# A change to a kernel

A Trainium2 kernel in raw Bass. Each change is traced through the code before it is run; then its result is given, and at the end why.

## The inputs

The reference program's inputs, by name, type and shape:

~~~text
x: float32 [12500, 64]
src: int32 [400000]
dst: int32 [400000]
edge_attr_64: float32 [400000, 64]
edge_type_8: int32 [400000]
node_type_4: int32 [12500]
L0_gnn_W1: float32 [128, 64]
L0_gnn_b1: float32 [64]
L0_gnn_W2: float32 [64, 64]
L0_gnn_b2: float32 [64]
L1_gnn_u: float32 [128, 64]
L1_gnn_W1: float32 [192, 64]
L1_gnn_b1: float32 [64]
L1_gnn_W2: float32 [64, 64]
L1_gnn_b2: float32 [64]
L2_gnn_W_gc: float32 [64, 3]
L2_gnn_b_gc: float32 [1, 3]
L2_gnn_W_lin: float32 [64, 64]
L2_gnn_b_lin: float32 [64]
L3_gnn_Wk: float32 [4, 64, 64]
L3_gnn_Wq: float32 [4, 64, 64]
L3_gnn_Wv: float32 [4, 64, 64]
L3_gnn_Wa: float32 [4, 64, 64]
L3_gnn_rel_att: float32 [4, 8, 16, 16]
L3_gnn_rel_msg: float32 [4, 8, 16, 16]
L3_gnn_rel_pri: float32 [4, 8]
~~~

## The kernel

This version passes the check below. Parts that the changes do not touch are left out, as marked.

~~~python
from contextlib import ExitStack
import concourse.bass as bass
from concourse import mybir
P = 128
SUB = 5
KS = 5
COLS = SUB * KS
F = 64
NB = 7
H, HD, ET, NTY = 4, 16, 8, 4
HR = HD + 1
ROW3 = H * (HR + 1)
# ... lines 13 to 40 left out
def gnn_program(nc, x, src, dst, attr, etype, ntype, w, out):
# ... lines 42 to 49 left out
    NBAT = NT // NB
# ... lines 51 to 70 left out
    with ExitStack() as ctx, ExitStack() as ctx_a, ExitStack() as ctx_e, ExitStack() as ctx_b, ExitStack() as ctx_p, ExitStack() as ctx_0, ExitStack() as ctx_1, ExitStack() as ctx_2:
        def sb(name, shape, dt=F32, stack=ctx):
            return stack.enter_context(nc.sbuf_tensor(name, shape, dt))
        def sem(name):
            return ctx.enter_context(nc.semaphore(name))
        pair = [ctx.enter_context(nc.psum_tensor(f"pair{i}", [P, 1024], F32)) for i in range(2)]
        bank = [ctx.enter_context(nc.psum_tensor(f"bank{i}", [P, 512], F32)) for i in range(4)]
# ... lines 78 to 87 left out
        zero_bf = sb("zero_bf", [P, P], BF16)
        iota_i = sb("iota_i", [P, P], I32)
        iota_bf = sb("iota_bf", [P, P], BF16)
        up_bf = sb("up_bf", [P, P], BF16)
# ... lines 92 to 247 left out
        d_q, d_pr, d_ar, d_mp, d_m, d_dm, d_ex, d_wm, d_ta, d_acc, d_st = [
            sem("d_" + n) for n in ("side", "prod", "score", "open", "max", "diff", "exp", "wmsg",
                                    "decay", "acc", "staged")]
# ... lines 251 to 257 left out
        n_use, n_v, n_s, n_rt, n_m, n_ev = [{c: sem(f"n{c}_{n}") for c in "123"} for n in
# ... lines 259 to 337 left out
        def _(sp):
# ... lines 339 to 465 left out
        def _(pool):
# ... lines 467 to 568 left out
        def _(act):
# ... lines 570 to 572 left out
            def products(b, i):
                act.wait_ge(l_tr, b + 1)
                stage_x(b + 1)
                act.activation(xTs[i][:, 0:4, :], pair[0][0:F, 0:512].rearrange("p (c n) -> p c n", c=4),
                               ACT.Copy).then_inc(l_ev, 1)
                act.activation(xTs[i][:, 4:NB, :], pair[0][0:F, 512:512 + (NB - 4) * P]
# ... lines 579 to 581 left out
                act.activation(bst[i][:], pair[1][:, 0:NB * P].rearrange("p (c n) -> p c n", n=P)[:, :, F:2 * F],
# ... lines 583 to 634 left out
            def node_columns(c, m):
                for i, n, source in ((0, 4, 0), (4, NB - 4, 512)):
                    act.activation(cT[0:m, i:i + n, :], pair[0][0:m, source:source + n * P].rearrange(
                        "p (c n) -> p c n", c=n), ACT.Copy).then_inc(n_ev[c], 1)
            def hidden1(b):
                act.wait_ge(n_m["1"], hidden_made(b))
                for i, n, source in ((0, 4, 0), (4, NB - 4, 512)):
                    act.activation(hTn[0:F, i:i + n, :], pair[1][0:F, source:source + n * P].rearrange(
# ... lines 643 to 683 left out
            def evac_rows(n):
                for hb in range(2):
                    act.wait_ge(tp4, n * 2 + (hb + 1))
                    if hb == 0:
                        act.wait_ge(t_o[n % 2], 16 * (n // 2) + 16)
                    act.activation(trow[n % 2][:, :, hb * F:(hb + 1) * F],
                                   pair[1][:, 512 * hb:512 * hb + 512].rearrange("p (e f) -> p e f", e=ET),
                                   ACT.Copy).then_inc(ta3, 1)
            columns2(0)
            root("2", 0, 4)
            columns2(1)
            evac_xm(0)
            evac_kv(0)
            for n in range(NT):
                b, j = n // NB, n % NB
                if n + 1 < NT:
                    evac_xm(n + 1)
                evac_rows(n)
                if n + 1 < NT:
                    evac_kv(n + 1)
                if j == 1 and b + 1 < NBAT:
                    root("2", b + 1, 4)
                if j == 2 and b + 2 < NBAT:
                    columns2(b + 2)
            stage("d", d_st, t_idx, 0, 0, True)
            def phase_d(t, tp, first):
                for k in range(KS):
                    n = t * KS + k
                    q = (tp + k) % 2
                    act.wait_ge(d_dm, n * 2 + 2)
                    if not (first and k < 2):
                        act.wait_ge(d_acc, n - 1)
                    act.activation(al[q][:], dm[q][:, 0, :, :], ACT.Exp).then_inc(d_ex, 1)
                    act.activation(wm[q][:, :, :, HD], dm[q][:, 1, :, :], ACT.Exp).then_inc(d_ex, 1)
                    if k == 2:
                        if not first:
                            act.wait_ge(d_acc, t * KS)
                        stage("d", d_st, t_idx, t + 1, 1 - tp, True)
            each_iteration(act, phase_d)
            act.wait_ge(k_sc, 1)
            act.activation(fullT[0:H * HR, :, :], fullT[0:H * HR, :, :], ACT.Exp).then_inc(k_ev, 1)
            act.wait_ge(k_sc, 2)
            act.activation(hw[:, 1:3], hw[:, 1:3], ACT.Exp).then_inc(k_ev, 1)
            def columns3(b):
                act.wait_ge(n_m["3"], b * 2 + 1)
                for i, n in ((0, 4), (4, NB - 4)):
                    act.activation(cT[0:F, i:i + n, :], bank[i // 4][0:F, 0:n * P].rearrange("p (c n) -> p c n", c=n),
                                   ACT.Copy).then_inc(n_ev["3"], 1)
            columns3(0)
            for b in range(NBAT):
                if b + 1 < NBAT:
                    columns3(b + 1)
                root("3", b, 4)
        @block.tensor
        def _(pe):
            def transposes(dst_pair, source, m):
                pe.nop(nofuse=True)
                for i in range(NB):
                    last = pe.transpose(dst_pair[0:m, i * P:(i + 1) * P], source[:, i, 0:m], ident[:])
                return last
            pe.wait_ge(cst_v, 3)
            pe.wait_ge(pre, 5)
            def weights():
                pe.wait_ge(wprep, 2)
                for e in range(ET):
                    last = pe.matmul(bank[0][0:F, e * F:(e + 1) * F], rat[:, e, :], rat[:, e, :], start=True, stop=True)
                last.then_inc(prep_m, 1)
                pe.matmul(bank[1][0:F, 0:1], w1u_1[:], u_col[:], start=True, stop=True).then_inc(prep_m, 1)
                pe.wait_ge(wprep, 3)
                for o in range(0, NC, 512):
                    n = min(512, NC - o)
                    last = pe.matmul(pair[0][:, o:o + n], ones[0:1, :], joins[0:1, 0, o:o + n], start=True, stop=True)
                last.then_inc(prep_m, 1)
                pe.wait_ge(wprep, 5)
            def x_products(b, i):
                pe.wait_ge(l_ev, b * 2 + 2)
                pe.wait_ge(l_a, b + 1)
                for c in range(NB):
                    last = pe.matmul(pair[1][:, c * P:(c + 1) * P], xTs[i][:, c, :],
                                     w_ab[:].rearrange("p a f -> p (a f)"), start=True, stop=True)
                last.then_inc(l_mm, 1)
            def products(b, i):
                if isinstance(b, int) and b == 0:
                    weights()
                pe.wait_ge(l_st, b + 1)
                transposes(pair[0], xst, F).then_inc(l_tr, 1)
                x_products(b, i)
            hist = bank[2][:, 0:NT]
            pe.matmul(hist, zero_bf[:], zero_bf[:, 0:NT], start=True, stop=False, skip_group_check=True)
            acc = bank[3][:, 0:SUB * NT]
            flat = lambda v: v.rearrange("p s h -> p (s h)")
            for s in range(SUB):
                counts = bank[1][0:GRP * HIS, s * (GRP * LOS):(s + 1) * (GRP * LOS)]
                for c in range(CL // CHUNK):
                    n = s * (CL // CHUNK) + c
                    pe.wait_ge(a_cnt, 2 * n + 2)
                    for g in range(0, CHUNK, GRP):
                        last = pe.matmul(counts, of_hi[n % 2][:, g:g + GRP, :].rearrange("p c h -> p (c h)"),
                                         of_lo[n % 2][:, g:g + GRP, :].rearrange("p c h -> p (c h)"),
                                         start=c == 0 and g == 0, stop=c == CL // CHUNK - 1 and g == CHUNK - GRP)
                    last.then_inc(a_ctm, 1)
            pe.wait_ge(a_cnt, 2 * SUB * (CL // CHUNK) + 1)
            pe.matmul(bank[0][:, 0:SUB * NT].rearrange("p (s h) -> p s h", s=SUB), ones[0:GRP * HIS, :],
                      by_h[:, :, 0:NT], start=True, stop=True).then_inc(a_sum, 1)
            pe.wait_ge(a_base, 1)
            pe.matmul(acc, ones[0:1, :], flat(base[0:1]), start=True, stop=False, skip_group_check=True
                      ).then_inc(a_init, 1)
            def phase_a(t, tp, first):
                for k in range(KS):
                    n, q = t * KS + k, (tp + k) % 2
                    pe.wait_ge(a_oh, n + 1)
                    pe.matmul(acc, up_bf[:], flat(oh_s[q][:]), start=False, stop=False, skip_group_check=True
                              ).then_inc(a_pos, 1)
                    pe.wait_ge(a_od, n * 2 + 2)
                    for s in range(SUB):
                        last = pe.matmul(hist, oh_lo[q][:, s, :], oh_hi[q][:, s, :], start=False, stop=False,
                                         skip_group_check=True)
                    last.then_inc(a_red, 1)
                    pe.wait_ge(a_prod, n + 1)
                    pe.matmul(acc, lo_bf[:], flat(oh_s[q][:]), start=False, stop=False, skip_group_check=True
                              ).then_inc(a_adv, 1)
            with_products(pe, phase_a, products)
            pe.matmul(hist, zero_bf[:], zero_bf[:, 0:NT], start=False, stop=True,
                      skip_group_check=True).then_inc(a_hist, 1)
            pe.wait_ge(a_pre, 1)
            pe.matmul(bank[0][:, 0:NT], upper[:], deg[:], start=True, stop=True)
            pe.matmul(bank[1][:, 0:NT], ones[:], deg[:], start=True, stop=True).then_inc(a_hist, 1)
            pe.wait_ge(a_end, 1)
            pe.transpose(bank[2][0:NT, 0:P], ends[:, 3, :], ident[:]).then_inc(a_hist, 1)
            pe.wait_ge(a_end, 2)
            for o in range(0, NPAIR, 512):
                n = min(512, NPAIR - o)
                last = pe.matmul(pair[0][:, o:o + n], ones[0:NT, :], past[:, o:o + n], start=True, stop=True)
            last.then_inc(a_hist, 1)
            pe.wait_ge(a_done, 1)
            def rows_T(t, tp, k, early):
                q = (tp + k) % 2
                n = t * KS + k
                pe.wait_ge(b_u, n + 1)
                if not early:
                    pe.wait_ge(b_h, n * 2 - 2)
                pe.nop(nofuse=True)
                for i in range(2):
                    pe.transpose(bank[q][:, i * P:(i + 1) * P],
                                 ub[q][:, 2 * i:2 * i + 2, :].rearrange("p s f -> p (s f)"), ident[:])
                pe.transpose(bank[q][0:F, 2 * P:3 * P], ub[q][:, 4, :], ident[:]).then_inc(b_tr, 1)
            def messages(t, tp, k, early):
                q = (tp + k) % 2
                n = t * KS + k
                pe.wait_ge(b_h, n * 2 + 2)
                if not early:
                    pe.wait_ge(b_s, n - 1)
                o = bank[2 + q]
                for i in range(2):
                    pe.matmul(o[:, i * P:(i + 1) * P], hT[q][:, i, :], w2_0[:].rearrange("p a f -> p (a f)"),
                              start=True, stop=True)
                pe.matmul(o[:, 2 * P:2 * P + F], hT[q][0:F, 2, :], w2_0[0:F, 0, :], start=True, stop=True
                          ).then_inc(b_msg, 1)
            def bucket_sums(j, i, early):
                pe.wait_ge(p_oh, j + 1)
                if not early:
                    pe.wait_ge(p_ac, j - 1)
                for s in range(SUB):
                    last = pe.matmul(pair[i % 2][:, 0:AGW], ohb[i % 2][:, s, :], blk[i][:, s, 0:AGW],
                                     start=(s == 0), stop=(s == SUB - 1))
                last.then_inc(p_mm, 1)
            def phase_b(t, tp, first):
                for k in range(KS):
                    rows_T(t, tp, k, first and k < 2)
                    if k:
                        messages(t, tp, k - 1, first and k - 1 < 2)
                    elif not first:
                        messages(t - 1, 1 - tp, KS - 1, False)
                    for i in SPREAD[k]:
                        bucket_sums(t * PER + i, i, first and i < 2)
            each_iteration(pe, phase_b)
            messages(T - 1, 0, KS - 1, False)
            def carry(n, width, parts):
                pe.wait_ge(k_tl, n + 1)
                for j in range(parts):
                    for s in range(SUB):
                        last = pe.transpose(pair[j][0:width, s * P:(s + 1) * P], tails[:, s, j, 0:width], ident[:])
                last.then_inc(k_tr, 1)
                pe.wait_ge(k_fu, n + 1)
                for j in range(parts):
                    into = carT[0:width, j, 0:NC].rearrange("w (p s) -> w s p", s=SUB)
                    for s in range(SUB):
                        last = pe.transpose(bank[j][:, s * width:(s + 1) * width], into[:, s, :],
                                            ident[0:width, 0:width])
                last.then_inc(k_tb, 1)
            carry(0, F, 1)
            def columns1(b):
                pe.wait_ge(n_v["1"], b + 1)
                transposes(pair[0], comb[b % 3], 2 * F).then_inc(n_m["1"], 1)
            columns1(0)
            for b in range(NBAT):
                pe.wait_ge(n_ev["1"], columns_done(b))
                for i, n in ((0, 4), (4, NB - 4)):
                    last = pe.matmul(pair[1][0:F, i * P:(i + n) * P], w1_1[:],
                                     cT[:, i:i + n, :].rearrange("p c n -> p (c n)"), start=True, stop=True)
                last.then_inc(n_m["1"], 1)
                if b + 1 < NBAT:
                    columns1(b + 1)
                pe.wait_ge(n_ev["1"], hidden_done(b))
                for i in range(NB):
                    last = pe.matmul(bank[0][:, i * F:(i + 1) * F], hTn[:, i, :], w2_1[:], start=True, stop=True)
                last.then_inc(n_m["1"], 1)
            carry(1, F, 1)
            def columns2(b):
                pe.wait_ge(n_v["2"], b + 1)
                if b:
                    pe.wait_ge(n_ev["2"], 2 * b)
                transposes(pair[0], ya[b % 3], F).then_inc(n_m["2"], 1)
            def products2(b):
                pe.wait_ge(n_ev["2"], 2 * b + 2)
                if b:
                    pe.wait_ge(n_s["2"], b)
                for i in range(NB):
                    last = pe.matmul(bank[2][:, i * (F + 3):(i + 1) * (F + 3)], cT[0:F, i, :], w_2[:],
                                     start=True, stop=True)
                last.then_inc(n_m["2"], 1)
            def xm_T(n):
                pe.wait_ge(tv, n // NB + 1)
                if n >= 2:
                    pe.wait_ge(ta1, n - 1)
                pe.nop(nofuse=True)
                for a in range(2):
                    last = pe.transpose(bank[0][:, (2 * (n % 2) + a) * P:(2 * (n % 2) + a + 1) * P],
                                        xm[n // NB % 2][:, n % NB, 2 * a:2 * a + 2, :].rearrange("p a f -> p (a f)"), ident[:])
                last.then_inc(tp1, 1)
            def project(n):
                pe.wait_ge(ta1, n + 1)
                if n >= 2:
                    pe.wait_ge(ta2, n - 1)
                for a in range(2):
                    pe.matmul(bank[1][:, n % 2 * P:n % 2 * P + P], w_kvq[:, a, 0:2 * F], xmT[n % 2][:, a, :],
                              start=(a == 0), stop=(a == 1))
                if n % NB == 0 and n:
                    pe.wait_ge(tq, n // NB)
                for a in range(2):
                    last = pe.matmul(bank[3][:, n % NB * F:n % NB * F + F], xmT[n % 2][:, a, :],
                                     w_kvq[:, a, 2 * F:3 * F], start=(a == 0), stop=(a == 1))
                last.then_inc(tp2, 1)
            def typed_rows(n):
                pe.wait_ge(ta2, n + 1)
                pe.wait_ge(ta3, n * 2 + 2)
                pe.nop(nofuse=True)
                for g in range(2):
                    rows_ = slice(g * F, (g + 1) * F)
                    pe.matmul(pair[1][:, g * 512:(g + 1) * 512], kvT[n % 2][rows_, :],
                              w_rel[rows_].rearrange("p e f -> p (e f)"), start=True, stop=True).then_inc(tp4, 1)
            for b in range(2):
                columns2(b)
                products2(b)
            xm_T(0)
            project(0)
            for n in range(NT):
                b, j = n // NB, n % NB
                if n + 1 < NT:
                    xm_T(n + 1)
                typed_rows(n)
                if n + 1 < NT:
                    project(n + 1)
                if b + 2 < NBAT:
                    if j == 1:
                        columns2(b + 2)
                    if j == 4:
                        products2(b + 2)
            carry(2, H * HR, 2)
            for b in range(NBAT):
                pe.wait_ge(n_v["3"], b + 1)
                pe.nop(nofuse=True)
                for i in range(NB):
                    last = pe.transpose(bank[i // 4][0:F, i % 4 * P:(i % 4 + 1) * P], ya[b % 3][:, i, :], ident[:])
                last.then_inc(n_m["3"], 1)
                pe.wait_ge(n_ev["3"], b * 2 + 2)
                if b:
                    pe.wait_ge(tv, NBAT + b)
                for i in range(NB):
                    o = pair[1][:, i * 256:(i + 1) * 256] if i < 4 else pair[0][:, (i - 4) * 256:(i - 3) * 256]
                    last = pe.matmul(o, cT[0:F, i, :], w_a3[:].rearrange("p a f -> p (a f)"),
                                     start=True, stop=True)
                last.then_inc(n_m["3"], 1)
        @block.vector
        def _(v):
            TT = v.tensor_tensor
            TS = v.tensor_scalar
            tokens = iter(range(20))
            def token():
                i = next(tokens)
                return v.memset(marks[:, i:i + 1], 0.0)
            v.memset(zeros[:], 0.0).then_inc(zeroed, 1)
            v.memset(x_sb[:, NT - 1:NT + NB, :], 0.0).then_inc(zeroed, 1)
            v.memset(w_rel[:], 0.0).then_inc(zeroed, 1)
            v.memset(w2_0[:], 0.0).then_inc(zeroed, 1)
            v.memset(src_i[:, :, CL:CL + KS], 0).then_inc(zeroed, 1)
            v.memset(t_idx[:, :, CL:CL + KS], 0).then_inc(zeroed, 1)
            v.memset(cont[:, :, CL:CL + KS], 0.0).then_inc(zeroed, 1)
            v.memset(cont[:, :, 0:1], 0.0).then_inc(zeroed, 1)
            v.memset(nt_i[:], 0).then_inc(zeroed, 1)
            for sems in (r_out, t_o, l_out):
                for q in sems:
                    token().then_inc(q, 16)
            token().then_inc(ta3, 2)
            token().then_inc(l_a, 1)
            v.memset(ones[:], 1.0).then_inc(cst_v, 1)
            for i in range(2):
                v.memset(at[i][:, :, :, F:F + 1], 1.0).then_inc(pre, 1)
            v.memset(zero_bf[:], 0.0).then_inc(pre, 1)
            v.memset(eps_c[:], LN_EPS).then_inc(pre, 1)
            v.memset(nmask[:, :, NT:NT + 1], 0.0).then_inc(pre, 1)
            v.memset(before_i[:, 0:1], -1).then_inc(zeroed, 1)
            v.wait_ge(pre, 5)
            link = Link(v, ch_pre, 0)
            v.wait_ge(cst_p, 7)
            v.tensor_copy(idn_bf[:], ident[:]).then_inc(cst_v, 1)
            v.tensor_copy(iota_bf[:], iota_i[:]).then_inc(cst_v, 1)
            link(v.tensor_copy(hcol[:], iota_i[:]))
            link(v.tensor_copy(up_bf[:], upper[:]))
            link(TS(lo_bf[:], upper[:], -1.0, 1.0, ALU.mult, ALU.add))
            v.wait_ge(zeroed, ZR)
            v.wait_ge(src_in, 16)
            def part(parts, ids_, *ops):
                link(TS(part_i[:], ids_[:, :, 0:CL], *ops))
                link(v.tensor_copy(parts[:, :, 0:CL], part_i[:]))
            for parts in (s_hb, d_hi, d_lo):
                link(v.memset(parts[:, :, CL:CL + KS], 0))
            part(d_hi, src_i, 10, None, ALU.logical_shift_right)
            part(d_lo, src_i, 7, LOS - 1, ALU.logical_shift_right, ALU.bitwise_and)
            part(s_hb, src_i, 7, None, ALU.logical_shift_right)
            for s in range(SUB):
                for c in range(CL // CHUNK):
                    n, cols_ = s * (CL // CHUNK) + c, slice(c * CHUNK, (c + 1) * CHUNK)
                    if n >= 2:
                        v.wait_ge(a_ctm, n - 1)
                    TT(of_hi[n % 2][:], spread_mid(iota_bf[:, 0:HIS], CHUNK), spread(d_hi[:, s, cols_], HIS), ALU.is_equal
                       ).then_inc(a_cnt, 1)
                    TT(of_lo[n % 2][:], spread_mid(iota_bf[:, 0:LOS], CHUNK), spread(d_lo[:, s, cols_], LOS), ALU.is_equal
                       ).then_inc(a_cnt, 1)
            v.wait_ge(a_ctm, SUB * (CL // CHUNK))
            v.wait_ge(cst_c, 4 + GRP)
            for s in range(SUB):
                link(TT(joint[:, s], bank[1][0:GRP * HIS, s * (GRP * LOS):(s + 1) * (GRP * LOS)]
                        .rearrange("p (c l) -> p c l", c=GRP), spread(own_c[:], LOS), ALU.mult))
            link(v.tensor_reduce(by_lo[:], joint[:].rearrange("p s c l -> p s l c"), AX, ALU.add))
            for s in range(SUB):
                link(TT(by_h[:, s].rearrange("p (h l) -> p h l", h=HIS), spread_mid(by_lo[:, s], HIS), spread(own_h[:], LOS),
                        ALU.mult))
            token().then_inc(a_cnt, 1)
            v.wait_ge(ids_in, 32)
            part(d_hi, dst_i, 7, None, ALU.logical_shift_right)
            v.wait_ge(a_sum, 1)
            link(v.tensor_copy(cntp[:], bank[0][:, 0:SUB * NT].rearrange("p (s h) -> p s h", s=SUB)))
            link(v.tensor_reduce(ends[:, 0, :], cntp[:].rearrange("p s h -> p h s"), AX, ALU.add))
            v.tensor_tensor_scan(ends[:, 1, :], ones[:, 0:NT], ends[:, 0, :], 0.0, ALU.mult, ALU.add).then_inc(ch_pre, 1)
            link.n += 1
            v.wait_ge(ch_pre, link.n)
            link(TT(base[:, 0, :], ends[:, 1, :], ends[:, 0, :], ALU.subtract))
            for s in range(1, SUB):
                link(TT(base[:, s, :], base[:, s - 1, :], cntp[:, s - 1, :], ALU.add))
            token().then_inc(a_base, 1)
            link(TS(part_i[:], dst_i[:], 127, None, ALU.bitwise_and))
            v.tensor_copy(d_lo[:, :, 0:CL], part_i[:]).then_inc(prep, 1)
            def heads_of_chains():
                v.wait_ge(ids_in, 32)
                link(TT(cont[:, :, 1:CL], dst_i[:, :, 1:CL], dst_i[:, :, 0:CL - 1], ALU.is_equal))
# ... lines 1050 to 1060 left out
            def weights():
# ... lines 1062 to 1081 left out
                link(v.tensor_copy(fj[:], pair[0][:, 0:NC]))
                TS(fjp[:], fj[:], 1.0, FAR, ALU.subtract, ALU.mult).then_inc(wprep, 1)
            def side_rows(b, i):
# ... lines 1085 to 1087 left out
                TT(side[:, bass.ds(b * NB, NB), :],
                   pair[1][:, 0:NB * P].rearrange("p (c n) -> p c n", n=P)[:, :, 0:F],
# ... lines 1090 to 1154 left out
            link(TS(lo_of[:], pair[0][:, 0:NPAIR], float(P), None, ALU.mult))
            link(TT(past[0:1, :], jj[0:1, :], pair[0][0:1, 0:NPAIR], ALU.subtract))
            link(TS(pair_i[0:1, 0, :], past[0:1, :], float(CL - 1), None, ALU.min))
            TS(pair_i[0:1, 1, :], pair[0][0:1, 0:NPAIR], float(NT - 1), None, ALU.min).then_inc(a_tab, 1)
# ... lines 1159 to 1204 left out
            def add_bucket(j, i, first):
# ... lines 1206 to 1209 left out
                TT(side[:, bass.ds(tile, 1), :], side[:, bass.ds(tile, 1), :], pair[i % 2][:, 0:F].unsqueeze(1), ALU.add)
                TT(cnt[:, bass.ds(tile, 1)], cnt[:, bass.ds(tile, 1)], pair[i % 2][:, F:AGW], ALU.add).then_inc(p_ac, 1)
            def phase_b(t, tp, first):
                v.wait_ge(b_st, t * 2 + 2)
                v.wait_ge(e_in[tp], sides(0, t, tp))
                for k in range(KS):
                    n = t * KS + k
                    back = (t, tp, k - 2) if k >= 2 else None if first else (t - 1, 1 - tp, k + KS - 2)
                    was_first = first and k == 2
                    if back:
                        if not was_first:
                            v.wait_ge(b_s, n - 2)
                        open_max(*back, was_first)
# ... lines 1223 to 1226 left out
                    if back:
                        run_max(*back)
# ... lines 1229 to 1247 left out
            def carry(n, width, parts, run_done):
# ... lines 1249 to 1257 left out
                for j in range(parts):
                    klink(v.tensor_copy(tailT[0:width, j, :].rearrange("w (p s) -> w s p", s=SUB),
                                       pair[j][0:width, 0:NC].rearrange("w (s p) -> w s p", s=SUB)))
# ... lines 1261 to 1342 left out
            link1(TT(x_sb[:, 0:NT, :], x_sb[:, 0:NT, :], spread_mid(blin[:], NT), ALU.add))
            def phase_c(t, tp, first):
                v.wait_ge(c_st, t * 2 + 2)
                v.wait_ge(r_out[tp], sides(1, t, tp))
                for k in range(KS):
                    n = t * KS + k
                    if not (first and k == 0):
                        v.wait_ge(c_s, n)
                    TT(p1[:], previous(tp, k, F, first), spread(ct[tp][:, :, k], F), ALU.mult).then_inc(c_t1, 1)
                    v.wait_ge(c_t1, n + 1)
                    gathered(v, 1, t, k)
                    TT(run_view(tp, F)[:, :, k, :], p1[:], gat[:, k, :, 0:F], ALU.add).then_inc(c_s, 1)
            each_iteration(v, phase_c)
            def gather2(b):
                r = rows_in(b, 1)
                if b >= 3:
                    v.wait_ge(n_m["2"], (b - 3) * 2 + 1)
                TT(ya[b % 3][:], r[:, :, 0:F], spread(cols(dr, b), F), ALU.mult).then_inc(n_v["2"], 1)
            def update2(b):
                z = yb[b % 3][:]
                o = bank[2][:, 0:NB * (F + 3)].rearrange("p (c f) -> p c f", c=NB)
                g = sq[:, :, 0:3]
                v.wait_ge(n_m["2"], b * 2 + 2)
                link2(TT(g, o[:, :, F:F + 3], spread_mid(bgc[:], NB), ALU.add))
                link2(TS(g, g, 0.0, None, ALU.max))
                link2(v.tensor_reduce(sm[:, 0, :], g, AX, ALU.max))
                link2(TT(g, g, spread(sm[:, 0, :], 3), ALU.is_equal))
                link2(v.tensor_reduce(sm[:, 1, :], g, AX, ALU.add))
                link2(TT(z, o[:, :, 0:F], spread(sm[:, 1, :], F), ALU.mult))
                link2(TT(z, z, x_rows(b), ALU.add))
                link2(norm("2", link2, z, 4, root_of("2"), x_rows(b)))
                typed(b)
            def typed(b):
                if b >= 2:
                    v.wait_ge(tp1, NB * (b - 1))
                TT(xm[b % 2][:], x_rows(b).unsqueeze(2).broadcast_to([P, NB, NTY, F]),
                   nmask[:, :, b * NB:(b + 1) * NB].rearrange("p y t -> p t y").unsqueeze(3).broadcast_to([P, NB, NTY, F]),
                   ALU.mult).then_inc(tv, 1)
            def queries(b):
                v.wait_ge(tp2, NB * (b + 1))
                v.tensor_copy(side[:, b * NB:(b + 1) * NB, :], bank[3][:, 0:NB * F].rearrange("p (c f) -> p c f", c=NB)
                              ).then_inc(tq, 1)
            carry(1, F, 1, c_s)
            gather2(0)
            gather2(1)
            update2(0)
            for b in range(NBAT):
                if b:
                    queries(b - 1)
                if b + 2 < NBAT:
                    gather2(b + 2)
                if b + 1 < NBAT:
                    update2(b + 1)
            queries(NBAT - 1)
            def rows3(tp):
                return run_sb[tp][:].rearrange("p s (k h d) -> p s k h d", k=KS, h=H)
            zrow = zst[:].rearrange("p s (h d) -> p s h d", h=H)
            def before3(tp, k, first):
                if k:
                    return rows3(tp)[:, :, k - 1]
                return zrow if first else rows3(1 - tp)[:, :, KS - 1]
            def weigh(t, tp, k):
                n, q = t * KS + k, (tp + k) % 2
                v.wait_ge(d_ex, n * 2 + 2)
                TT(wm[q][:, :, :, 0:HD], gat[:, k, :, F:2 * F].rearrange("p s (h d) -> p s h d", h=H),
                   spread(wm[q][:, :, :, HD], HD), ALU.mult).then_inc(d_wm, 1)
            def decay(t, tp, k, first):
                n, q = t * KS + k, (tp + k) % 2
                if not (first and k == 0):
                    v.wait_ge(d_acc, n)
                TT(ta[:], before3(tp, k, first)[:, :, :, 0:HR], spread(al[q][:], HR), ALU.mult).then_inc(d_ta, 1)
            def accumulate(t, tp, k):
                n, q = t * KS + k, (tp + k) % 2
                v.wait_ge(d_ta, n + 1)
                v.wait_ge(d_wm, n + 1)
                TT(rows3(tp)[:, :, k, :, 0:HR], ta[:], wm[q][:], ALU.add).then_inc(d_acc, 1)
            def phase_d(t, tp, first):
                v.wait_ge(d_st, t * 2 + 2)
                v.wait_ge(e_in[tp], sides(1, t, tp))
                v.wait_ge(r_out[tp], sides(2, t, tp))
                for k in range(KS):
                    n, q = t * KS + k, (tp + k) % 2
                    back = (t, tp, k - 1) if k else None if first else (t - 1, 1 - tp, KS - 1)
                    if back:
                        weigh(*back)
                    if not (first and k == 0):
                        v.wait_ge(d_pr, n)
                        v.wait_ge(d_ar, n)
                    v.nop(nofuse=True)
                    begin(tp, k).then_inc(d_q, 1)
                    if back:
                        decay(*back, first and k == 1)
                    v.wait_ge(d_q, n + 1)
                    gathered(v, 2, t, k)
                    TT(pr[:], gat[:, k, :, 0:F], cur[:], ALU.mult).then_inc(d_pr, 1)
                    if back:
                        accumulate(*back)
                    v.wait_ge(d_pr, n + 1)
                    if not (first and k == 0):
                        v.wait_ge(d_dm, n * 2)
                    v.tensor_reduce(ar[:], pr[:].rearrange("p s (h d) -> p s h d", h=H), AX, ALU.add
                                    ).then_inc(d_ar, 1)
                    TT(mp[:], before3(tp, k, first)[:, :, :, HR], spread(pn[tp][:, :, k], H), ALU.add
                       ).then_inc(d_mp, 1)
                    v.wait_ge(d_ar, n + 1)
                    v.wait_ge(d_mp, n + 1)
                    mx = rows3(tp)[:, :, k, :, HR]
                    TT(mx, mp[:], ar[:], ALU.max).then_inc(d_m, 1)
                    v.wait_ge(d_m, n + 1)
                    if not (first and k < 2):
                        v.wait_ge(d_ex, n * 2 - 2)
                    TT(dm[q][:, 0], mp[:], mx, ALU.subtract).then_inc(d_dm, 1)
                    TT(dm[q][:, 1], ar[:], mx, ALU.subtract).then_inc(d_dm, 1)
            each_iteration(v, phase_d)
            weigh(T - 1, 0, KS - 1)
            decay(T - 1, 0, KS - 1, False)
            accumulate(T - 1, 0, KS - 1)
            def gather3(b):
                a = rows_in(b, 2).rearrange("p c (h d) -> p c h d", h=H)
                inv = s4[:, b % 3]
                if b >= 3:
                    v.wait_ge(n_v["3"], b - 2)
                    v.wait_ge(n_m["3"], (b - 3) * 2 + 1)
                link3(v.reciprocal(inv, a[:, :, :, HD]))
                link3(TT(inv, inv, spread(cols(dmask, b), H), ALU.mult))
                TT(ya[b % 3][:].rearrange("p c (h d) -> p c h d", h=H), a[:, :, :, 0:HD], spread(inv, HD), ALU.mult
                   ).then_inc(n_v["3"], 1)
            def update3(b):
                z = yb[b % 3][:]
                v.wait_ge(n_m["3"], b * 2 + 2)
                for c0, n, o in ((0, 4, pair[1]), (4, NB - 4, pair[0])):
                    ins = TT(sel[:, c0:c0 + n], o[:, 0:n * 256].rearrange("p (c a f) -> p c a f", c=n, a=NTY),
                             nmask[:, :, b * NB + c0:b * NB + c0 + n].rearrange("p y t -> p t y").unsqueeze(3)
                             .broadcast_to([P, n, NTY, F]), ALU.mult)
                    if c0 == 0:
                        link3(ins)
                    else:
                        ins.then_inc(tv, 1)
                v.wait_ge(tv, NBAT + b + 1)
                link3(TT(sel[:, :, 0:2], sel[:, :, 0:2], sel[:, :, 2:4], ALU.add))
                link3(TT(z, sel[:, :, 0], x_rows(b), ALU.add))
                link3(TT(z, z, sel[:, :, 1], ALU.add))
                norm("3", link3, z, 4, root_of("3"), x_rows(b)).then_inc(n_use["3"], 1)
                v.wait_ge(n_use["3"], b + 1)
            carry(2, H * HR, 2, d_acc)
            stages(gather3, update3)
_INS = ["x", "src", "dst", "edge_attr_64", "edge_type_8", "node_type_4"]
_WEIGHTS = ["L0_gnn_W1", "L0_gnn_b1", "L0_gnn_W2", "L0_gnn_b2", "L1_gnn_u", "L1_gnn_W1", "L1_gnn_b1",
            "L1_gnn_W2", "L1_gnn_b2", "L2_gnn_W_gc", "L2_gnn_b_gc", "L2_gnn_b_lin", "L3_gnn_Wk", "L3_gnn_Wq",
            "L3_gnn_Wv", "L3_gnn_Wa", "L3_gnn_rel_msg", "L3_gnn_rel_pri"]
def kernel(**inputs):
    import numpy as _np
    import concourse.bacc as _bacc
    from concourse import mybir as _mybir
    from concourse.bass_utils import run_bass_kernel_spmd as _run
    nc = _bacc.Bacc("TRN2", target_bir_lowering=False, num_devices=1)
    laid = {n: _np.ascontiguousarray(inputs[n]) for n in _INS + _WEIGHTS}
    laid["L2_W_lin_T"] = _np.ascontiguousarray(_np.asarray(inputs["L2_gnn_W_lin"]).T)
    laid["L3_rel_att_T"] = _np.ascontiguousarray(_np.asarray(inputs["L3_gnn_rel_att"]).transpose(0, 3, 1, 2))
    arrays, aps = {}, {}
    for name, a in laid.items():
        arrays[f"in_{name}"] = a
        aps[name] = nc.dram_tensor(f"in_{name}", a.shape, _mybir.dt.from_np(a.dtype), kind="ExternalInput").ap()
    shape = laid["x"].shape
    out = nc.dram_tensor("out_0", shape, _mybir.dt.float32, kind="ExternalOutput").ap()
    gnn_program(nc, *[aps.pop(n) for n in _INS], aps, out)
    r = _run(nc, [arrays], core_ids=[0])
    return r.results[0]["out_0"]
~~~

## The check

Each version is built for the chip and then run in the instruction-level simulator with its race detector on. The run must end, and the outputs must be finite and agree with the reference within bounds. A version can fail by a data race, a semaphore race, a deadlock, NaN or inf, wrong values, a read of memory that it has not written, or a refusal by the build. The simulator fills memory that was never written with NaN and refuses most reads of bytes that still belong to an earlier tile. The race detector takes semaphore waits and drains, with what follows from them, as order. Queue order serves between TensorE's matmuls and transposes, except in the row-tile case below; on another engine it does not order a compute instruction's write after an earlier compute instruction's read, whatever the distance. It also counts as data races, when nothing orders them, two engines on one PSUM bank and 32-partition quadrant, reads included; two matmuls from different row tiles of one tiling mode into one bank and quadrant; and two Pool instructions in which different Q7 cores both read or both write the same 16 partitions, the cores being counted from each operand's start partition. A wait on an engine's compute instruction covers its earlier compute instructions. Most reads of SBUF or PSUM bytes last written under another tensor's name are refused, padding included.

## Change 1, to the kernel above

~~~diff
--- before.py
+++ after.py
@@ -768,6 +768,9 @@
                 pe.wait_ge(l_st, b + 1)
                 transposes(pair[0], xst, F).then_inc(l_tr, 1)
                 x_products(b, i)
+            def keep_busy(n):
+                for _ in range(n):
+                    pe.matmul(pair[0][:, NB * P:(NB + 1) * P], zero_bf[:], up_bf[:], start=True, stop=True)
             hist = bank[2][:, 0:NT]
             pe.matmul(hist, zero_bf[:], zero_bf[:, 0:NT], start=True, stop=False, skip_group_check=True)
             acc = bank[3][:, 0:SUB * NT]
@@ -876,18 +879,22 @@
                 pe.wait_ge(n_v["1"], b + 1)
                 transposes(pair[0], comb[b % 3], 2 * F).then_inc(n_m["1"], 1)
             columns1(0)
+            keep_busy(12)
             for b in range(NBAT):
                 pe.wait_ge(n_ev["1"], columns_done(b))
                 for i, n in ((0, 4), (4, NB - 4)):
                     last = pe.matmul(pair[1][0:F, i * P:(i + n) * P], w1_1[:],
                                      cT[:, i:i + n, :].rearrange("p c n -> p (c n)"), start=True, stop=True)
                 last.then_inc(n_m["1"], 1)
+                keep_busy(12)
                 if b + 1 < NBAT:
                     columns1(b + 1)
+                    keep_busy(12)
                 pe.wait_ge(n_ev["1"], hidden_done(b))
                 for i in range(NB):
                     last = pe.matmul(bank[0][:, i * F:(i + 1) * F], hTn[:, i, :], w2_1[:], start=True, stop=True)
                 last.then_inc(n_m["1"], 1)
+                keep_busy(12)
             carry(1, F, 1)
             def columns2(b):
                 pe.wait_ge(n_v["2"], b + 1)
@@ -934,8 +941,11 @@
                               w_rel[rows_].rearrange("p e f -> p (e f)"), start=True, stop=True).then_inc(tp4, 1)
             for b in range(2):
                 columns2(b)
+                keep_busy(24)
                 products2(b)
+                keep_busy(24)
             xm_T(0)
+            keep_busy(12)
             project(0)
             for n in range(NT):
                 b, j = n // NB, n % NB
@@ -956,6 +966,7 @@
                 for i in range(NB):
                     last = pe.transpose(bank[i // 4][0:F, i % 4 * P:(i % 4 + 1) * P], ya[b % 3][:, i, :], ident[:])
                 last.then_inc(n_m["3"], 1)
+                keep_busy(12)
                 pe.wait_ge(n_ev["3"], b * 2 + 2)
                 if b:
                     pe.wait_ge(tv, NBAT + b)
@@ -964,6 +975,8 @@
                     last = pe.matmul(o, cT[0:F, i, :], w_a3[:].rearrange("p a f -> p (a f)"),
                                      start=True, stop=True)
                 last.then_inc(n_m["3"], 1)
+                if b + 1 < NBAT:
+                    keep_busy(12)
         @block.vector
         def _(v):
             TT = v.tensor_tensor
~~~

### Trace

1. Hunks in order, without judgement.
 - Hunk 1 defines `keep_busy(n)`: n matmuls into `pair[0][:, NB * P:(NB + 1) * P]`, stationary `zero_bf`, moving `up_bf`, `start=True, stop=True`, no wait and no increment. With NB=7 and P=128 the columns are 896 to 1023.
 - Hunk 2 (layer 1): 12 matmuls after `columns1(0)`, and in each trip after the `w1_1` products, after `columns1(b + 1)`, and after the `w2_1` products, the last just before `carry(1, F, 1)` on the final trip.
 - Hunk 3 (layer 2 prologue): 24 after each `columns2(b)`, 24 after each `products2(b)`, 12 after `xm_T(0)`.
 - Hunk 4 (layer 3): 12 after the transposes of `ya`, ahead of `pe.wait_ge(n_ev["3"], b * 2 + 2)`.
 - Hunk 5 (layer 3): 12 after the `w_a3` products, except on the last trip.

2. Are the operands legal and written? `zero_bf` and `up_bf` are both `[P, P]` BF16, made by `sb(...)` with the default `stack=ctx`, so their bytes are not handed on when the later stacks close. `zero_bf` is written by `v.memset(zero_bf[:], 0.0).then_inc(pre, 1)`, and PE waits `pe.wait_ge(pre, 5)`. `up_bf` is written by `link(v.tensor_copy(up_bf[:], upper[:]))`. That comes before the increments of `a_cnt` on the same engine, and PE waits those before any `keep_busy`; a wait covers earlier instructions. The output is fp32, 128 columns, 512 bytes, inside one bank. K=128 and M=128 use the full array, so no second row tile appears. The build and read checks close here.

3. Which bank is written? `pair[i]` is `[P, 1024]` F32, 4 KiB per partition, which is two 2 KiB banks: columns 0 to 511 and columns 512 to 1023. Columns 896 to 1023 lie in the second bank, over all four quadrants. `transposes(dst_pair, source, m)` writes columns 0 to 895; chunks i=4, 5, 6 fill 512 to 895 of that same second bank. No byte is shared, but the bank is.

4. Could the values suffer through the flags? Each added matmul has `start=True`, which by the Trainium skill's PSUM page clears written-bits over the bank and the quadrants, but not data. Nothing accumulates across instructions in `pair[0]` in these layers: the transposes and `w_a3` products are each single groups. The added result is zero times finite, into columns 896 to 1023. The printed readers of `pair[0]` in these layers stop at column 895 (`node_columns`: 512 + 3*128 = 896 exclusive) or earlier (`update3`, for one, at 767: 3*256 = 768). So the finite values would not change; the open matter is timing between engines on the bank.

5. Layer 1, first placement. PE runs `transposes(pair[0], comb[b % 3], 2 * F).then_inc(n_m["1"], 1)`, taking `n_m["1"]` to 1 on completion of the last transpose. Then come 12 matmuls into the second bank with no wait ahead of them. The ACT reader, as printed, is
 `act.activation(cT[0:m, i:i + n, :], pair[0][0:m, source:source + n * P]...).then_inc(n_ev[c], 1)`
 with pairs (0, 4, 0) and (4, 3, 512). The second of the two reads columns 512 to 895 over partitions 0 to m-1. The call for layer 1 and its wait stand in left-out lines, but the data it needs is what the transposes make.
 Question: does anything put that read after the 12 matmuls? ACT could do so only through an increment that PE issues after them. The next PE increment is on the `w1_1` products, and those sit behind `pe.wait_ge(n_ev["1"], columns_done(b))`, which waits for the very reads in question. So an ACT wait on a later PE increment would be a cycle.
 Does anything put the matmuls after the read? That needs a PE wait between `columns1(0)` and `keep_busy(12)`; there is none. The wait on `n_ev["1"]` comes behind the matmuls.
 So PE writes and the ACT read on the second bank of `pair[0]`, same quadrants, have no order. The PSUM page says two engines on one bank and quadrant collide even on disjoint columns, and the check counts that as a data race.

6. Middle trip, b=1 (taking NBAT above 2). After the `w1_1` products the `keep_busy` is safe from the b=1 column reads, since `n_ev["1"]` was waited first. After `columns1(2)`, 12 more follow with nothing between, so the step-5 pattern repeats for the columns of batch 2. The matmuls after the `w2_1` products come later still, with no wait for batch 2's ACT reads before them. On the last trip no `columns1` is issued, and the trailing matmuls meet no pending reader of `pair[0]`.

7. The `carry(1, F, 1)` that follows: PE transposes into `pair[0][0:64, s * P:(s+1) * P]` after the added matmuls on its own queue, and DVE reads after the increment of `k_tr`, covering the earlier matmuls. No clash there.

8. Layer 2. `columns2(0)` increments `n_m["2"]`, then 24 matmuls run before `products2(0)` waits `pe.wait_ge(n_ev["2"], 2 * b + 2)`, that is 2. The ACT column reads are what raise `n_ev["2"]` to 2, so this is the same unordered pair. The 24 after `products2(0)` are behind that wait and close. The 24 after `columns2(1)` repeat the fault. The 12 after `xm_T(0)` follow the wait for `n_ev["2"]` at 4 and close.

9. Layer 3. At b=1, `keep_busy(12)` precedes `pe.wait_ge(tv, NBAT + b)`. `update3(0)` reads `o[:, 0:n * 256]` of `pair[0]`, columns 0 to 767, so its second bank, and raises `tv` only on completion. The matmuls of hunk 4 do not wait for it. Hunk 5 is closer still: it follows `last.then_inc(n_m["3"], 1)`, the increment which releases that very DVE read. Both are PE against DVE on one bank.

10. Deadlock? `keep_busy` neither waits nor increments, so no semaphore count moves and no cycle is made.

11. Weighing. The earliest fault is in layer 1, right after `columns1(0)`: the added matmuls write the second bank of `pair[0]` while ACT's evacuation of columns 512 to 895 is pending, and no wait orders them on any schedule. Layers 2 and 3 repeat it. Values, NaN, build and semaphores look clean. The forecast is that the race detector stops this version on a PSUM bank conflict between PE and ACT.

Verdict before the run: it fails with a data race (chance of passing: 3 in 100).

### Result

The version failed with a data race.

~~~text
PsumBankConflict: PSUM bank conflict (core 0): Activation READ(pair0) and the earlier PE WRITE(pair0) both use PSUM bank 1, partitions 0-31, and nothing orders them: the earlier instruction is PE instruction #12745 and engine Activation is only synchronized with PE instructions through #12733.
Prior Instruction I-7601 :  PE Matmult out=[dt.float32@pair0_set+896:[[1024, 128], [1, 128]]] in=[dt.bfloat16@up_bf_set:[[128, 128], [1, 128]], dt.bfloat16@zero_bf_set:[[128, 128], [1, 128]]] start_tensor_calc=True stop_tensor_calc=True tile_size=(128, 128) tile_position=(0, 0) 
Current Instruction I-4481 : ACT Activation out=[dt.float32@cT_set+512:[[896, 128], [1, 384]]] in=[dt.float32@pair0_set+512:[[1024, 128], [1, 384]], 0, 1, 0] func=ActivationFunctionType.Copy  update:S[n1_act]++1
~~~

## Trying a fix

Step 5 found it: ACT's `cT` read of columns 512 to 895 meets the `keep_busy` write at 896, PSUM bank 1. #12733 to #12745 spans exactly `keep_busy(12)`. Retargeting its one output to `bank[3]`, outside pending reads, also mends layers 2 and 3 (steps 8 and 9).

~~~diff
--- before.py
+++ after.py
@@ -771,5 +771,5 @@
             def keep_busy(n):
                 for _ in range(n):
-                    pe.matmul(pair[0][:, NB * P:(NB + 1) * P], zero_bf[:], up_bf[:], start=True, stop=True)
+                    pe.matmul(bank[3][:, 0:P], zero_bf[:], up_bf[:], start=True, stop=True)
             hist = bank[2][:, 0:NT]
             pe.matmul(hist, zero_bf[:], zero_bf[:, 0:NT], start=True, stop=False, skip_group_check=True)
~~~

Layer 1 and layer 3 print no use of `bank[3]`. In layer 2 the fillers precede `project(0)`, whose products overwrite the columns before `queries` reads them. Layer 3's wait on `n_v["3"]` follows the last `queries`. The remaining risk is the left-out reader of phase B's messages: likely it finishes before the increment of `k_tl` that PE awaits in `carry(0, F, 1)`. No wait or count changes, so passing is very likely. Chance of passing: 93 in 100.

The patched version passed the check.

The pass confirms that moving the filler's output removes the reported conflict and that no other conflict shows; the patched version was not run on a chip. It cures the fault with no added wait and keeps every `keep_busy` call. "outside pending reads" rests partly on left-out lines, as the forecast allows. No run tested layers 2 and 3 alone. One sentence before the run is too broad: `project(0)` overwrites only columns 0 to 63 of `bank[3]`, and `project(1)` overwrites columns 64 to 127. Both come before `queries(0)` reads them, since it waits for `tp2` at 7. The same columns of `bank[2]` would not do: the 24 matmuls after each `products2(b)` would overwrite products that `update2` reads.

## Why change 1 failed

The rule is the check's own and that of the Trainium skill's PSUM page: two engines on one bank and 32-partition quadrant must be ordered, even at disjoint columns. Before the change, `pe.wait_ge(n_ev["1"], columns_done(b))` stood between one layer 1 batch's transposes into `pair[0]` and the next batch's, with no write to `pair[0]` in between.

A chip would be exposed too: by the PSUM page the hardware does not arbitrate, so a real overlap raises `PSUM_COLLISION` and colliding readers mostly get wrong data. Whether these accesses overlap on a chip is not run.

The trace in hindsight. Step 5 decided it, and the first run reported the pair it named.

At least two claims rested on left-out lines. Step 6 says of the matmuls after the `w2_1` products "with no wait for batch 2's ACT reads before them", yet `pe.wait_ge(n_ev["1"], hidden_done(b))` precedes them, and neither that count nor ACT's order is printed. Step 9 says "The matmuls of hunk 4 do not wait for it", yet `n_v["3"]` is waited before them and the order inside `stages` is not printed.

The further pairs of steps 8 and 9 were not reported by the run. In the patched version those matmuls remain but no longer write `pair[0]`, so its pass does not show which of those pairs would have been refused.

To carry over. When filler matmuls are added into unused columns of a PSUM tensor, find the 2 KiB bank of those columns and every other engine that may still read or write that bank in the same 32-partition quadrants. Separate columns do not help, and a wait placed after the filler does not hold the filler back.
